# A change to a kernel

A Trainium2 kernel in raw Bass. Each change is traced through the code before it is run; then its result is given, and at the end why.

## The inputs

From the reference program:

~~~python
kernel_name = 'mk_flamingo_gated_d2_seqx_r8_3b70f5'
~~~

The reference program's inputs, by name, type and shape:

~~~text
x: float32 [32, 128, 128]
ctx_1024: float32 [32, 128, 128]
g_xattn: float32 [2]
g_ffn: float32 [2]
L0_xattn_ifgate_w: float32 [16, 384]
L0_xattn_ifgate_b: float32 [16]
L0_xattn_outnorm_w: float32 [128]
L0_ffn_W1: float32 [512, 128]
L0_ffn_b1: float32 [512]
L0_ffn_W2: float32 [128, 512]
L0_ffn_b2: float32 [128]
L1_ffn_gate_weight: float32 [8, 128]
L1_ffn_w1: float32 [8, 512, 128]
L1_ffn_b1: float32 [8, 512]
L1_ffn_w2: float32 [8, 128, 512]
L1_ffn_b2: float32 [8, 128]
~~~

## The kernel

This version passes the check below. Parts that the changes do not touch are left out, as marked.

~~~python
from contextlib import ExitStack
import concourse.bass as bass
import concourse.mybir as mybir
F32 = mybir.dt.float32
BF16 = mybir.dt.bfloat16
I32 = mybir.dt.int32
U32 = mybir.dt.uint32
ALU = mybir.AluOpType
ACT = mybir.ActivationFunctionType
AX = mybir.AxisListType.X
P = 128
B = 32
D = 128
NH, DH = 8, 16
HID = 512
NC = HID // P
E = 8
G4 = B // 4
TOK = B * P
KTH = 4 * 128 * 6
MAGIC = 12582912.0
BIG = 1e30
LN_EPS, NORM_EPS, BACKEND_EPS = 1e-5, 1e-6, 5e-5
GATE_CAP = 15.0
VW = DH + 1
# ... lines 26 to 30 left out
def program(nc, x, ctx_, g_x, g_f, if_w, if_b, on_w, a_w1, a_b1, a_w2, a_b2, gate_w, m_w1, m_b1, m_w2, m_b2, out):
    with ExitStack() as stack:
        def sb(name, shape, dt=F32):
            return stack.enter_context(nc.sbuf_tensor(name, shape, dt))
        def sem(name):
            return stack.enter_context(nc.semaphore(name))
        def dram(name, shape, dt):
            return nc.dram_tensor(name, shape, dt)
        xs = sb("xs", [P, B, D])
        cs = sb("cs", [P, B, D])
        xn_w1 = sb("xn_w1", [P, B * D])
        kT_w2 = sb("kT_w2", [P, B * D])
        A = sb("A", [P, 16384])
        Bm = sb("Bm", [P, 14848])
        slab = sb("slab", [P, 2048])
        slab2 = sb("slab2", [P, 512])
        PS = stack.enter_context(nc.psum_tensor("PS", [P, 8, 512], F32))
        xn = xn_w1[:].rearrange("p (b d) -> p b d", b=B)
        kT = kT_w2
        qT = A[:, 0:4096]
        bmask = A[:, 8192:10240].bitcast(BF16).rearrange("p (k h t) -> p k h t", k=4, h=NH)
        av = A[:, 10240:12288].rearrange("p (w g t) -> p w g t", w=2, g=G4)
        av_res = A[:, 12288:14336].rearrange("p (w g t) -> p w g t", w=2, g=G4)
        av_cut = A[:, 14336:15360].bitcast(BF16).rearrange("p (w g t) -> p w g t", w=2, g=G4)
        av_part = A[:, 15360:16384].bitcast(BF16).rearrange("p (w g t) -> p w g t", w=2, g=G4)
        vaug = Bm[:, 0:4352].rearrange("p (b w) -> p b w", b=B)
        oall = Bm[:, 4352:8704].rearrange("p (b w) -> p b w", b=B)
# ... lines 58 to 64 stand in the diff
        xqT = Bm[:, 10240:12288].bitcast(BF16)
        xT2 = Bm[:, 0:1024].rearrange("p (s t) -> p s t", s=2)
        xTsq = Bm[:, 1024:2048].rearrange("p (s t) -> p s t", s=2)
        dsq = Bm[:, 2048:6144].rearrange("p (b j) -> p b j", b=B)
        dist = Bm[:, 6144:10240].rearrange("p (b j) -> p b j", b=B)
        dring = A[:, 0:8192].rearrange("p (s r j) -> p s r j", s=2, r=RC)
        kb = A[:, 8192:16384].bitcast(BF16).rearrange("p (i j) -> p i j", i=P)
        rring = Bm[:, 0:2 * (RC + 1) * RW].rearrange("p (s r j) -> p s r j", s=2, r=RC + 1)
        o0 = 2 * (RC + 1) * RW
        r9 = Bm[:, o0:o0 + 9 * RW].rearrange("p (r j) -> p r j", r=9)
        o0 += 9 * RW
        ch_m = Bm[:, o0:o0 + 1024].rearrange("p (r j) -> p r j", r=8)
        ch_g = Bm[:, o0 + 1024:o0 + 2048].rearrange("p (r j) -> p r j", r=8)
# ... lines 78 to 95 left out
        identb = sb("identb", [P, P], BF16)
# ... lines 97 to 102 left out
        hidx = sb("hidx", [P, 8], I32)
        hidf = sb("hidf", [P, 8])
        pm = sb("pm", [P, 16])
# ... lines 106 to 111 stand in the diff
        ifb_b = sb("ifb_b", [P, 16])
        onw_b = sb("onw_b", [P, D])
        tgr = sb("tgr", [P, 4])
        tg = sb("tg", [P, 4])
        ab1_n = Bm[0:NC, 9088:9216]
        ab2_b = sb("ab2_b", [P, D])
        gw_n = Bm[0:E, 9216:9344]
        mb1_n = Bm[0:E * NC, 9344:9472]
        b2blk = sb("b2blk", [32, 4, D])
# ... lines 121 to 126 left out
        expnm = sb("expnm", [P, B, NH])
        fin = slab[:, 1280:2048].rearrange("p (k m) -> p k m", k=3)
        kslot = slab2[:, 256:512].rearrange("p (s t) -> p s t", s=2)
        qslot = slab[:, 0:512].rearrange("p (s r t) -> p s r t", s=2, r=2)
# ... lines 131 to 140 stand in the diff
        ee = sb("ee", [B, P + 4])
        rowm = sb("rowm", [B, P])
        pathm = Bm[:, 4096:8192].rearrange("p (b j) -> p b j", b=B)
        hmm = sb("hmm", [P, 2, B])
        selw = A[:, 16000:16384].bitcast(BF16).rearrange("p (k n) -> p k n", k=3)
        eT = sb("eT", [P, 2, B])
        aa_tmp = Bm[:, 10752:14848].rearrange("p (b d) -> p b d", b=B)
        wraw = slab[:, 0:1024].rearrange("p (s c) -> p s c", s=2)
        wcp = slab[:, 1024:2048].rearrange("p (s c) -> p s c", s=2)
        lg = A[:, 15360:15616].rearrange("p (b e) -> p b e", b=B)
        gts = A[:, 15616:15872].rearrange("p (b e) -> p b e", b=B)
        gtT = A[0:32, 15872:16128].rearrange("p (s t) -> p s t", s=2)
# ... lines 153 to 156 left out
        ykept = Bm[:, 0:4096].rearrange("p (e c) -> p e c", e=E)
        gbias = Bm[:, 4096:8192]
# ... lines 159 to 161 left out
        S = {n: sem(n) for n in (
            "pool_step", "dve_step", "act_step",
            "consts_made", "small_in", "b2_in", "small_turned", "small_kept", "tg_in_ready", "tg_ready",
            "csq_done", "bn_done", "ln_sqrt", "ln_done", "q_turned", "c_turned", "q_kept", "k_kept",
# ... lines 166 to 172 stand in the diff
            "x3T_turned", "x3T_kept", "dsum_done", "dsq_ready", "dist_ready", "d_out", "row_done",
            "r_out", "r9_in", "left_ready", "k_made", "k_cut", "k_out", "k_in",
            "track_done", "e_turned", "e_kept", "path_ready", "expanded", "expanded_added",
# ... lines 176 to 183 left out
        def bank(n, a=0, b=512):
            return PS[:, n, a:b]
        def bankb(n):
            return PS[:, n, 0:256].bitcast(BF16)
        def g4(ap, g):
            return ap[:, 4 * g:4 * g + 4]
        def four(ap):
# ... lines 191 to 196 stand in the diff
            if n < E:
                dst, src = four(wraw[:, n % 2, :]), m_w1[n].rearrange("(c p) d -> p c d", c=NC)
            else:
                dst, src = wraw[:, n % 2, :], m_w2[n - E]
            pool.dma_start(dst, src).then_inc(raw_in[n % 2], 16)
        def steps_out(sp, c):
            sp.wait_ge(S["k_cut"], c + 1)
            for q in range(4):
                sp.dma_start(k_dram[:, RC * c + 8 * q:RC * c + 8 * q + 8], ch_d[32 * q:32 * q + 32]).then_inc(S["k_out"], 16)
            sp.wait_ge(S["k_out"], 64 * (c + 1))
            sp.dma_start(kb[0:B, RC * c:RC * c + RC], k_dram[:, RC * c:RC * c + RC]).then_inc(S["k_in"], 16)
        def back_steps(dve, link, c):
# ... lines 209 to 220 left out
            dve.tensor_tensor(ch_d[:, :, 1:P], ch_s[:, :, 1:P], ch_s[:, :, 0:P - 1], ALU.subtract).then_inc(S["k_cut"], 1)
        block = stack.enter_context(nc.Block())
        @block.sync
        def _(sp):
            small = [(ifw_n, if_w), (ifb_b[:], if_b.partition_broadcast(P)),
                     (onw_b[:], on_w.partition_broadcast(P)),
# ... lines 227 to 229 left out
            for c in range(4):
                sp.dma_start(xs[:, 8 * c:8 * c + 8], x[8 * c:8 * c + 8].rearrange("b t d -> t b d")).then_inc(x_in[c], 16)
                sp.dma_start(cs[:, 8 * c:8 * c + 8], ctx_[8 * c:8 * c + 8].rearrange("b t d -> t b d")).then_inc(ctx_in[c], 16)
                if c == 0:
                    for dst, src in small:
                        sp.dma_start(dst, src).then_inc(S["small_in"], 16)
# ... lines 236 to 242 stand in the diff
                sp.wait_ge(S["dist_ready"], g + 1)
                sp.dma_start(d_dram[4 * g:4 * g + 4].rearrange("b i j -> i b j"), g4(dist, g)).then_inc(S["d_out"], 16)
            sp.wait_ge(S["d_out"], 16 * G4)
            for c in range(2):
                sp.dma_start(dring[0:B, c], d_dram[:, RC * c:RC * c + RC]).then_inc(d_in[c], 16)
            for c in range(NRC):
                sp.wait_ge(S["row_done"], RC * (c + 1))
                lo = 0 if c == 0 else 1
                sp.dma_start(r_dram[:, RC * c + lo:RC * c + RC + 1], rring[0:B, c % 2, lo:RC + 1]).then_inc(S["r_out"], 16)
                if c + 2 < NRC:
                    sp.dma_start(dring[0:B, c % 2], d_dram[:, RC * (c + 2):RC * (c + 3)]).then_inc(d_in[c % 2], 16)
                sp.wait_ge(S["r_out"], 16 * (c + 1))
                if c >= 1:
                    sp.wait_ge(S["left_ready"], c)
                for q in range(4):
                    rows = r_dram[:, RC * c + 8 * q:RC * c + 8 * q + 9]
                    sp.dma_start(r9[32 * q:32 * q + 32], rows).then_inc(S["r9_in"], 16)
# ... lines 260 to 262 left out
            for blk in range(2):
                sp.wait_ge(S["bias_added"], blk + 1)
                sp.dma_start(out[4 * blk:4 * blk + 4].rearrange("b t d -> t b d"), g4(xs, blk)).then_inc(S["stored"], 16)
            with sp.Fori(2, G4) as blk:
                sp.wait_ge(S["y_added"], blk * E + (E + 2))
                sp.dma_start(out[bass.ds(blk * 4, 4)].rearrange("b t d -> t b d"),
                             xs[:, bass.ds(blk * 4, 4)]).then_inc(S["stored"], 16)
            sp.wait_ge(S["stored"], 16 * G4)
        @block.gpsimd
        def _(pool):
            steps = [0]
            def link(ins):
                steps[0] += 1
                ins.then_inc(S["pool_step"], 1)
                pool.wait_ge(S["pool_step"], steps[0])
            pool.sem_inc(S["h_low_even"], 2)
            pool.memset(identf[:], 0.0)
            pool.memset(identb[:], 0.0)
            pool.memset(tri[:], 1.0)
            pool.memset(neg[:], 0.0)
            pool.memset(ones[:], 1.0)
# ... lines 284 to 289 stand in the diff
            pool.affine_select(out=identb[:], in_=identb[:], compare_op=ALU.not_equal, fill=1.0, base=0, pattern=line, channel_multiplier=-1)
            pool.affine_select(out=tri[:], in_=tri[:], compare_op=ALU.is_ge, fill=0.0, base=0, pattern=line, channel_multiplier=-1)
            pool.affine_select(out=neg[:], in_=neg[:], compare_op=ALU.is_ge, fill=-BIG, base=0, pattern=line, channel_multiplier=-1).then_inc(S["consts_made"], 1)
            for c in range(4):
                pool.wait_ge(ctx_in[c], 16)
            v4 = vaug.rearrange("p b (h w) -> p (b h) w", h=NH)
# ... lines 296 to 305 stand in the diff
            raw_load(pool, 1)
            pool.wait_ge(S["dsum_done"], G4)
            for n in range(2 * E):
                wh, wl = (w1h, w1l) if n < E else (w2h, w2l)
# ... lines 310 to 312 left out
                src = four(wcp[:, n % 2, :])
                link(pool.tensor_scalar(wh[:, n % E], src, 1.0, 0.0, ALU.mult, ALU.add))
                pool.tensor_tensor(wl[:, n % E], src, wh[:, n % E], ALU.subtract).then_inc(S["w_split"], 1)
# ... lines 316 to 333 left out
        def _(act):
            steps = [0]
            def link(ins):
                steps[0] += 1
                ins.then_inc(S["act_step"], 1)
                act.wait_ge(S["act_step"], steps[0])
            def ln(n):
                for h in range(2):
                    act.wait_ge(S["bn_done"], 2 * n + h + 1)
                    act.activation(lnt[:, 5, 16 * h:16 * h + 16], lnt[:, 4, 16 * h:16 * h + 16], ACT.Sqrt, bias=cst[:, 0:1]).then_inc(S["ln_sqrt"], 1)
            act.sem_inc(S["exp_done"], 2)
            act.sem_inc(S["o_kept"], 2)
# ... lines 346 to 350 left out
            act.activation(aa_tmp, cs[:], ACT.Square).then_inc(S["csq_done"], 1)
            ln(0)
            for g in range(G4):
                act.wait_ge(S["c_turned"], g + 1)
                act.activation(kT[:, 512 * g:512 * g + 512], bank(2 + g % 2), ACT.Copy).then_inc(S["k_kept"], 1)
            act.wait_ge(S["gates_biased"], 1)
            act.activation(pre, pre, ACT.Tanh, scale=1.0 / GATE_CAP).then_inc(S["gates_capped"], 1)
            act.wait_ge(S["gates_capped"], 1)
            link(act.activation(nlf, pre[:, :, NH:2 * NH], ACT.Exp, scale=-GATE_CAP))
# ... lines 360 to 365 stand in the diff
                    o = 2 * VW * (m % 2)
                    own = PS[:, 6 + m % 2, o:o + 4 * 7 * VW].rearrange("p (j w) -> p j w", j=4)[:, :, 0:VW]
                    act.activation(oall[:, bass.ds(g * 4 + m // 2, 1), 4 * VW * (m % 2):4 * VW * (m % 2) + 4 * VW]
                                   .rearrange("p b (j w) -> p (b j) w", j=4), own, ACT.Copy).then_inc(S["o_kept"], 1)
                for k in range(4):
                    for half in range(2):
                        u = g * 8 + (2 * k + half)
                        act.wait_ge(S["ld_ready"], u + 1)
                        act.wait_ge(S["prod_done"], u + 1)
                        act.activation(decay[:, half, :], bank(half), ACT.Exp).then_inc(S["exp_done"], 1)
# ... lines 376 to 398 stand in the diff
                for c in range(NC):
                    act.wait_ge(S["ffn1_done"], NC * nb + c + 1)
                    act.activation(hid[:, c, 512 * nb:512 * nb + 512], bank(2 + c), ACT.Gelu, scale=qs[:, 12:13],
                                   bias=small_t[:, 80 + c:81 + c]).then_inc(S["gelu_done"], 1)
            act.wait_ge(S["scale_ready"], 3)
            for nb in range(G4):
                v = hid[:, :, 512 * nb:512 * nb + 512]
                act.activation(v, v, ACT.Identity, scale=qs[:, 16:17], bias=cst[:, 2:3]).then_inc(S["h_scaled"], 1)
            ln(2)
            for g in range(G4 + 1):
                if g < G4:
# ... lines 410 to 413 left out
                    act.activation(xTsq[:, g % 2, :], bank(g % 2), ACT.Square).then_inc(S["x3T_kept"], 1)
                if g >= 1:
                    act.wait_ge(S["dsq_ready"], g)
                    act.activation(g4(dist, g - 1), g4(dsq, g - 1), ACT.Sqrt).then_inc(S["dist_ready"], 1)
            for n in range(2 * E):
# ... lines 419 to 421 left out
                act.activation(wcp[:, n % 2, :], bank(4 + n % 2), ACT.Copy).then_inc(S["raw_kept"], 1)
            ln(3)
            for g in range(G4):
# ... lines 425 to 428 left out
                act.activation(x4f[:, g % 2, :], bank(g % 2), ACT.Copy).then_inc(S["x4_kept"], 1)
            def gelu(blk, e):
                for c in range(NC):
# ... lines 432 to 434 left out
                    act.activation(hf[:, c, :], bank(c), ACT.Gelu_apprx_tanh, bias=b1).then_inc(S["h_gelu"], 1)
            def keep_y(e):
                act.wait_ge(S["y_ready"], e + 3)
                act.activation(ykept[:, e, :], bank(4 + e % 2), ACT.Copy).then_inc(S["y_added"], 1)
# ... lines 439 to 444 left out
            for e in range(1, E + 2):
                if e - 1 < G4:
                    act.wait_ge(S["gt_turned"], e)
                    act.activation(gtT[:, (e - 1) % 2, :], PS[0:32, 6, 0:P], ACT.Copy).then_inc(S["gt_kept"], 1)
                if e >= 2:
                    act.wait_ge(S["gb_done"], e - 1)
                    act.activation(gbias[:, 512 * (e - 2):512 * (e - 1)], bank(7), ACT.Copy).then_inc(S["gb_kept"], 1)
                if e < E:
                    gelu(1, e)
            with act.Fori(2, G4) as blk:
# ... lines 455 to 457 left out
        def _(dve):
            steps = [0]
            def link(ins):
                steps[0] += 1
                ins.then_inc(S["dve_step"], 1)
# ... lines 463 to 492 stand in the diff
                ts(gq[0:2, 2:4], identf[0:2, 0:2], gq[0:2, 0:1], None, ALU.mult).then_inc(S["mm_global"], 1)
                dve.wait_ge(S["mm_spread"], n + 1)
                link(dve.tensor_copy(mm[:, 2:4], bank(7, P, P + 2)))
            def affine(o):
                q = lambda k: qs[:, o + k:o + k + 1]
                link(dve.tensor_tensor(q(0), mm[:, 2:3], mm[:, 3:4], ALU.add))
                link(ts(q(1), q(0), 1.0 / 255.0, 1e-8, ALU.mult, ALU.max))
                link(dve.reciprocal(q(0), q(1)))
                link(ts(q(2), q(0), mm[:, 3:4], MAGIC, ALU.mult, ALU.add))
                link(ts(q(2), q(2), MAGIC, -128.0, ALU.subtract, ALU.add))
                link(ts(q(2), q(2), -128.0, 127.0, ALU.max, ALU.min))
                ts(q(3), q(2), -1.0, MAGIC + 127.0, ALU.mult, ALU.add)
                link(ts(q(2), q(2), -1.0, MAGIC - 128.0, ALU.mult, ALU.add))
            dve.sem_inc(S["prod_done"], 2)
# ... lines 507 to 513 stand in the diff
            ts(pidx[:, 1:2], pidx[:, 0:1], 3, 3, ALU.logical_shift_right, ALU.bitwise_and)
            ts(pidx[:, 2:3], pidx[:, 0:1], 4, 1, ALU.logical_shift_right, ALU.bitwise_and)
            ts(pidx[:, 3:4], pidx[:, 0:1], 7, None, ALU.bitwise_and)
            link(ts(pidx[:, 4:5], pidx[:, 0:1], 5, None, ALU.logical_shift_right))
            ts(pm[:, 0:1], pidx[:, 2:3], 0.0, None, ALU.is_equal)
            ts(pm[:, 1:2], pidx[:, 2:3], 1.0, None, ALU.is_equal)
            ts(pm[:, 2:3], pidx[:, 1:2], 1.0, -1.0, ALU.is_ge, ALU.mult)
            ts(pm[:, 3:4], pidx[:, 1:2], 2.0, -1.0, ALU.is_ge, ALU.mult)
            ts(pm[:, 4:5], pidx[:, 1:2], 3.0, None, ALU.is_lt)
            dve.tensor_copy(pm[:, 5:6], pidx[:, 3:4])
            for k in range(4):
                ts(pm[:, 6 + k:7 + k], pidx[:, 4:5], float(k), None, ALU.is_equal)
# ... lines 526 to 528 left out
            for k in range(4):
                ts(selb[:, k, :], ones[:], pm[:, 6 + k:7 + k], None, ALU.mult)
                ins = ts(bmask[:, k], last(hpos[:], P), pm[:, 6 + k:7 + k], None, ALU.mult)
# ... lines 532 to 537 left out
            ln(0, xs, xn, x_here)
            dve.wait_ge(S["small_turned"], 1)
            link(dve.tensor_copy(small_t[:, 0:92], bank(6, 0, 92)))
            dve.tensor_tensor(wkv[:], small_t[:, 16:32], small_t[:, 32:48], ALU.add).then_inc(S["small_kept"], 1)
            for g in range(G4):
                dve.wait_ge(S["q_turned"], g + 1)
# ... lines 544 to 551 stand in the diff
            link(dve.scalar_tensor_tensor(out=a_tok, in0=pre[:, :, 0:NH], scalar=GATE_CAP, in1=csum, op0=ALU.mult, op1=ALU.add))
            arep = A[:, 12288:13312].rearrange("p (b r h) -> p b r h", b=B, r=4)
            dve.tensor_copy(arep, a_tok.unsqueeze(2).to_broadcast([P, B, 4, NH])).then_inc(S["a_ready"], 1)
            for j in range(2):
# ... lines 556 to 561 left out
            for j in range(2):
                dve.wait_ge(S["m_turned"], j + 1)
                mtok = bank(2 + j).rearrange("p (b r h) -> p b r h", b=16, r=4)[:, :, 0, :]
                ins = dve.tensor_tensor(expnm[:, 16 * j:16 * j + 16, :], ncs[:, 16 * j:16 * j + 16, :], mtok, ALU.subtract)
# ... lines 566 to 570 left out
            link(dve.scalar_tensor_tensor(out=fl(av_res), in0=fl(av_cut), scalar=pm[:, 2:3], in1=fl(av), op0=ALU.mult, op1=ALU.add))
            link(dve.tensor_copy(fl(av_cut), fl(av_res)))
            link(dve.scalar_tensor_tensor(out=fl(av_res), in0=fl(av_cut), scalar=pm[:, 3:4], in1=fl(av_res), op0=ALU.mult, op1=ALU.add))
            link(ts(fl(av_part), fl(av_res), pm[:, 4:5], None, ALU.mult))
# ... lines 575 to 639 stand in the diff
                link(ts(v, v, qs[:, affine_x + 2:affine_x + 3], qs[:, affine_x + 3:affine_x + 4], ALU.max, ALU.min))
                ts(xq[:, 1024 * c:1024 * c + 1024], v, MAGIC, None, ALU.subtract).then_inc(S["xq_ready"], 1)
            for nb in range(G4):
                dve.wait_ge(S["gelu_done"], NC * (nb + 1))
                v = hid[:, :, 512 * nb:512 * nb + 512]
                dve.tensor_reduce(hmm[:, 0, NC * nb:NC * nb + NC], v, AX, ALU.max)
                ins = dve.tensor_reduce(hmm[:, 1, NC * nb:NC * nb + NC], v, AX, ALU.min)
            link(ins)
            dve.tensor_reduce(mm[:, 0:1], hmm[:, 0, :], AX, ALU.max)
            link(dve.tensor_reduce(mm[:, 4:5], hmm[:, 1, :], AX, ALU.min))
            ts(mm[:, 1:2], mm[:, 4:5], -1.0, None, ALU.mult).then_inc(S["mm_ready"], 1)
            spread(2)
# ... lines 652 to 655 left out
            dve.tensor_copy(qs[:, 16:17], qs[:, affine_h:affine_h + 1]).then_inc(S["scale_ready"], 1)
            def add2(nb):
                dve.wait_ge(S["ffn2_done"], nb + 1)
                dve.scalar_tensor_tensor(out=g4(xs, nb), in0=four(bank(nb % 2)), scalar=qs[:, 13:14], in1=g4(xs, nb),
                                         op0=ALU.mult, op1=ALU.add).then_inc(S["ffn2_added"], 1)
            dve.wait_ge(S["b2_added"], 1)
            for nb in range(G4):
# ... lines 663 to 665 left out
                ts(hq[:, :, 512 * nb:512 * nb + 512], v, MAGIC, None, ALU.subtract).then_inc(S["hq_ready"], 1)
# ... lines 667 to 710 left out
            for g in range(G4):
                dve.wait_ge(S["expanded"], g + 1)
                dve.scalar_tensor_tensor(out=g4(xs, g), in0=four(bank(1 + g % 2)), scalar=tg[:, 1:2], in1=g4(xs, g),
                                         op0=ALU.mult, op1=ALU.add).then_inc(S["expanded_added"], 1)
            dve.wait_ge(S["expanded_added"], G4)
            ln(3, xs, x4)
            for g in range(G4):
# ... lines 718 to 720 left out
                dve.tensor_tensor(x4l[:, w], x4f[:, g % 2, :], x4h[:, w], ALU.subtract).then_inc(S["x4_split"], 1)
# ... lines 722 to 758 left out
            def parts(blk, e):
                for c in range(NC):
# ... lines 761 to 769 left out
                    if not (isinstance(blk, int) and blk == 0) and c % 2:
                        dve.wait_ge(S["h_high"], blk * (E * NC) + (e * NC + c + 1))
                        dve.tensor_tensor(hl[:, e % 2, c, :], hf[:, c, :], hh[:, e % 2, c, :], ALU.subtract).then_inc(S["h_low_odd"], 1)
            def gated_sum(blk, e):
                dve.wait_ge(S["y_ready"], blk * E + (e + 3))
                dve.wait_ge(S["y_added"], blk * E + (e + 2))
                for k in range(4):
                    row = xs[:].rearrange("p b d -> p (b d)")[:, bass.ds(blk * 512 + k * P, P)]
# ... lines 778 to 781 left out
            def late_sum(e):
                for k in range(4):
                    if e:
                        dve.wait_ge(S["late_added"], 4 * (e - 1) + k + 1)
                    dve.scalar_tensor_tensor(out=xs[:, k, :], in0=ykept[:, e, P * k:P * k + P], scalar=gts[:, k, e:e + 1], in1=xs[:, k, :],
                                             op0=ALU.mult, op1=ALU.add).then_inc(S["late_added"], 1)
            def bias_sum(blk):
                rows = slice(512 * blk, 512 * blk + 512) if isinstance(blk, int) else bass.ds(blk * 512, 512)
                row = xs[:].rearrange("p b d -> p (b d)")[:, rows]
# ... lines 791 to 826 left out
        def _(pe):
            def spread(n):
                pe.wait_ge(S["mm_ready"], n + 1)
                pe.transpose(PS[0:2, 7, 0:P], mm[:, 0:2], identf[:]).then_inc(S["mm_turned"], 1)
                pe.wait_ge(S["mm_global"], n + 1)
                pe.matmul(bank(7, P, P + 2), ones[0:2, :], gq[0:2, 2:4], start=True, stop=True).then_inc(S["mm_spread"], 1)
            pe.sem_inc(S["sc_ready"], 4)
            pe.sem_inc(S["av_done"], 2)
# ... lines 835 to 842 left out
            for g in range(G4):
# ... lines 844 to 850 left out
                pe.wait_ge(S["ln_done"], g + 1)
                if g >= 2:
                    pe.wait_ge(S["q_kept"], g - 1)
                for k in range(4):
                    ins = pe.transpose(bank(g % 2, P * k, P * k + P), xn[:, 4 * g + k, :], identf[:])
                ins.then_inc(S["q_turned"], 1)
            pe.wait_ge(S["small_kept"], 1)
            for g in range(G4):
                pe.wait_ge(S["q_kept"], g + 1)
                pe.wait_ge(S["k_kept"], g + 1)
                for b in range(4 * g, 4 * g + 4):
                    o = bank(4, 16 * b, 16 * b + 16)
                    w = slice(P * b, P * b + P)
# ... lines 864 to 869 stand in the diff
            for j in range(2):
                for g in range(4):
                    ins = pe.transpose(bank(j, P * g, P * g + P), A[:, 12288 + P * (4 * j + g):12288 + P * (4 * j + g + 1)], identf[:])
# ... lines 873 to 881 left out
            with pe.Fori(0, G4) as g:
                def weigh(k, half):
                    u = g * 8 + (2 * k + half)
                    pe.wait_ge(S["prod_done"], u + 3)
                    pe.wait_ge(S["o_kept"], u + 1)
# ... lines 887 to 889 left out
                    ins.then_inc(S["av_done"], 1)
                for k in range(4):
                    for half in range(2):
                        u = g * 8 + (2 * k + half)
                        pe.wait_ge(S["exp_done"], u + 1)
# ... lines 895 to 898 left out
                        pe.matmul(bank(half), identb[:], rep(neg[:], 4), start=False, stop=True).then_inc(S["ld_ready"], 1)
                        pe.wait_ge(S["prod_done"], u + 1)
                        if half == 0:
                            pe.wait_ge(S["kslot_ready"], g * 4 + (k + 1))
                            pe.wait_ge(S["qslot_ready"], g * 4 + (k + 1))
                        for jj in range(2):
                            r = slice(64 * half + 32 * jj, 64 * half + 32 * jj + 32)
                            ins = pe.matmul(PS[:, 2 + 2 * half + jj, 0:256], kslot[r, k % 2, :], qslot[r, k % 2],
                                            start=True, stop=True)
                        ins.then_inc(S["sc_ready"], 1)
                        if half == 1:
                            weigh(k, 0)
# ... lines 911 to 926 stand in the diff
                    pe.wait_ge(S["xqT_kept"], nb - 1)
                for k in range(4):
                    b = 4 * nb + k
                    ins = pe.transpose(bankb(nb % 2)[:, P * k:P * k + P], xq[:, P * b:P * b + P], identb[:])
                ins.then_inc(S["xq_turned"], 1)
                pe.wait_ge(S["xqT_kept"], nb + 1)
                pe.wait_ge(S["wq_kept"], 2)
# ... lines 934 to 937 left out
            spread(2)
# ... lines 939 to 948 left out
            for g in range(G4 + 1):
                if g < G4:
                    pe.wait_ge(S["ln_done"], 2 * G4 + g + 1)
# ... lines 952 to 986 left out
            for g in range(G4 + 1):
                if g < G4:
                    pe.wait_ge(S["ln_done"], 3 * G4 + g + 1)
# ... lines 990 to 1026 left out
            def gated_bias(e):
                if e - 1 < G4:
                    if e >= 2:
                        pe.wait_ge(S["gt_kept"], e - 1)
                    pe.transpose(PS[0:32, 6, 0:P], gts[:, 4 * e - 4:4 * e, :].rearrange("p b e -> p (b e)"), identf[:]).then_inc(S["gt_turned"], 1)
# ... lines 1032 to 1082 left out
~~~

## The check

Each version is built for the chip and then run in the instruction-level simulator with its race detector on. The run must end, and the outputs must be finite and agree with the reference within bounds. A version can fail by a data race, a semaphore race, a deadlock, NaN or inf, wrong values, a read of memory that it has not written, or a refusal by the build. The simulator fills memory that was never written with NaN and refuses most reads of bytes that still belong to an earlier tile. The race detector takes semaphore waits and drains, with what follows from them, as order. Queue order serves between TensorE's matmuls and transposes, except in the row-tile case below; on another engine it does not order a compute instruction's write after an earlier compute instruction's read, whatever the distance. It also counts as data races, when nothing orders them, two engines on one PSUM bank and 32-partition quadrant, reads included; two matmuls from different row tiles of one tiling mode into one bank and quadrant; and two Pool instructions in which different Q7 cores both read or both write the same 16 partitions, the cores being counted from each operand's start partition. A wait on an engine's compute instruction covers its earlier compute instructions. Most reads of SBUF or PSUM bytes last written under another tensor's name are refused, padding included.

## Change 1, to the kernel above

~~~diff
--- before.py
+++ after.py
@@ -58,7 +58,7 @@
         decay = Bm[:, 8704:9728].rearrange("p (s c) -> p s c", s=2)
         smat = Bm[:, 9728:10752].rearrange("p (s c) -> p s c", s=2)
         mblk = Bm[:, 10752:14848].bitcast(BF16).rearrange("p (g h t) -> p g h t", g=G4, h=NH)
-        osq = A[:, 0:4096]
+        osq = A[:, 4096:8192]
         hid = A[:, 0:16384].rearrange("p (c t) -> p c t", c=NC)
         hq = Bm[:, 0:8192].bitcast(BF16).rearrange("p (c t) -> p c t", c=NC)
         xq = Bm[:, 8192:10240].bitcast(BF16)
@@ -106,6 +106,7 @@
         hneg = sb("hneg", [P, 8])
         hpos = sb("hpos", [P, 8])
         cst = sb("cst", [P, 8])
+        mhalf = sb("mhalf", [P, 32])
         bns = sb("bns", [P, B, 6])
         lnt = sb("lnt", [P, 8, B])
         ifw_n = Bm[0:16, 8704:9088]
@@ -131,10 +132,10 @@
         mm = sb("mm", [P, 24])
         gq = sb("gq", [2, 8])
         qs = sb("qs", [P, 40])
-        wtmp = Bm[:, 12288:13312]
-        w1n = Bm[:, 13312:13824]
-        w2n = Bm[:, 13824:14336]
-        wqb = Bm[:, 14336:14848].bitcast(BF16)
+        w1n = xn_w1[:, 0:512]
+        w2n = xn_w1[:, 512:1024]
+        wtmp = xn_w1[:, 1024:2048]
+        wqb = xn_w1[:, 3584:4096].bitcast(BF16)
         w1q = slab2[:, 0:256].bitcast(BF16)
         w2q = slab2[:, 256:512].bitcast(BF16).rearrange("p (c d) -> p c d", c=NC)
         aa = sb("aa", [P, B])
@@ -166,7 +167,7 @@
             "gates_summed", "gates_biased", "gates_capped", "nlf_ready", "cumsum_done", "a_ready", "a_turned",
             "m_ready", "m_turned", "m_tok_ready", "expnm_ready", "parts_ready", "mblk_ready", "vaug_ready",
             "kslot_ready", "qslot_ready", "ld_ready", "sc_ready", "exp_done", "prod_done", "av_done", "o_kept",
-            "osq_done", "osum_done", "osqrt_done",
+            "gain_ready", "norm_step", "onto_step", "osq_done", "osum_done", "x2_ready",
             "mm_ready", "mm_turned", "mm_global", "mm_spread", "scale_ready", "x_scaled", "xq_ready",
             "xq_turned", "xqT_kept", "aw_in", "w_scaled", "wq_ready", "wq_turned", "wq_kept",
             "ffn1_done", "gelu_done", "h_scaled", "hq_ready", "b2_added", "ffn2_done", "ffn2_added",
@@ -191,6 +192,8 @@
             return ap.rearrange("p (k t) -> p k t", k=4)
         def rep(ap, n):
             return ap.unsqueeze(1).to_broadcast([ap.shape[0], n, ap.shape[1]])
+        def heads(m):
+            return oall[:, bass.ds(m * 4, 4), :].rearrange("p b (h w) -> p (b h) w", h=NH)
         def last(ap, n):
             return ap.unsqueeze(2).to_broadcast([ap.shape[0], ap.shape[1], n])
         def raw_load(pool, n):
@@ -236,7 +239,7 @@
             sp.wait_ge(S["consts_made"], 1)
             for k in range(4):
                 sp.dma_start(b2blk[8 * k:8 * k + 8, k, :], m_b2).then_inc(S["b2_in"], 16)
-            sp.wait_ge(S["av_done"], 2 * B + 2)
+            sp.wait_ge(S["q_turned"], G4)
             sp.dma_start(w1n.rearrange("p (c d) -> p c d", c=NC), a_w1.rearrange("(c p) d -> p c d", c=NC)).then_inc(S["aw_in"], 16)
             sp.dma_start(w2n, a_w2).then_inc(S["aw_in"], 16)
             for g in range(G4):
@@ -284,6 +287,7 @@
             pool.iota(pidx[:, 0:1], [[0, 1]], base=0, channel_multiplier=1)
             pool.iota(hidx[:], [[1, 8]], base=0, channel_multiplier=0)
             pool.iota(iota2[:], [[2, P]], base=0, channel_multiplier=0, allow_small_or_imprecise_dtypes=True)
+            pool.memset(mhalf[:], -0.5)
             link(pool.memset(b2blk[:], 0.0))
             line = [[1, P]]
             pool.affine_select(out=identf[:], in_=identf[:], compare_op=ALU.not_equal, fill=1.0, base=0, pattern=line, channel_multiplier=-1)
@@ -296,10 +300,38 @@
             pool.memset(v4[:, :, DH:VW], 1.0)
             pool.tensor_scalar(v4[:, :, 0:DH], cs[:].rearrange("p b (h w) -> p (b h) w", h=NH), 1.0, 0.0, ALU.mult, ALU.add).then_inc(S["vaug_ready"], 1)
             pool.wait_ge(S["k_kept"], G4)
-            with pool.Fori(0, G4) as g:
-                for k in range(4):
-                    pool.wait_ge(S["sc_ready"], g * 8 + (2 * k + 2))
-                    pool.tensor_copy(kslot[:, k % 2, :], kT[:, bass.ds(g * 512 + k * P, P)]).then_inc(S["kslot_ready"], 1)
+            pool.wait_ge(S["gain_ready"], 1)
+            def slot_keys(g, k):
+                pool.wait_ge(S["sc_ready"], g * 8 + (2 * k + 2))
+                pool.tensor_copy(kslot[:, k % 2, :], kT[:, bass.ds(g * 512 + k * P, P)]).then_inc(S["kslot_ready"], 1)
+            def squares(m):
+                pool.wait_ge(S["o_kept"], m * 8 + 10)
+                o3 = heads(m)[:, :, 0:DH]
+                pool.tensor_tensor(osq[:, bass.ds(m * 512, 512)].rearrange("p (m w) -> p m w", w=DH), o3, o3, ALU.mult).then_inc(S["osq_done"], 1)
+            def onto(m):
+                def chain(ins, i):
+                    ins.then_inc(S["onto_step"], 1)
+                    pool.wait_ge(S["onto_step"], m * 3 + i)
+                pool.wait_ge(S["osum_done"], m + 1)
+                t = osq[:, bass.ds(m * 512, 512)]
+                f = fin[:, 1, bass.ds(m * 32, 32)]
+                chain(pool.tensor_tensor(f, f, mhalf[:], ALU.pow), 1)
+                chain(pool.tensor_tensor(t.rearrange("p (m w) -> p m w", w=DH), heads(m)[:, :, 0:DH], last(f, DH), ALU.mult), 2)
+                t4 = four(t)
+                chain(pool.tensor_tensor(t4, t4, rep(onw_b[:], 4), ALU.mult), 3)
+                row = xs[:, bass.ds(m * 4, 4), :]
+                pool.tensor_tensor(row, row, t4, ALU.add).then_inc(S["x2_ready"], 1)
+            for k in range(4):
+                slot_keys(0, k)
+            with pool.Fori(1, G4) as g:
+                slot_keys(g, 0)
+                slot_keys(g, 1)
+                squares(g - 1)
+                slot_keys(g, 2)
+                onto(g - 1)
+                slot_keys(g, 3)
+            squares(G4 - 1)
+            onto(G4 - 1)
             pool.wait_ge(S["scale_ready"], 2)
             pool.tensor_tensor(xs[:], xs[:], rep(ab2_b[:], B), ALU.add).then_inc(S["b2_added"], 1)
             raw_load(pool, 0)
@@ -360,6 +392,9 @@
             act.activation(nlf, nlf, ACT.Ln, bias=cst[:, 3:4]).then_inc(S["nlf_ready"], 1)
             act.wait_ge(S["m_tok_ready"], 1)
             act.activation(expnm[:], expnm[:], ACT.Exp).then_inc(S["expnm_ready"], 1)
+            act.wait_ge(S["scale_ready"], 1)
+            act.activation(wtmp[:, 0:HID], w1n, ACT.Identity, scale=qs[:, 2:3], bias=cst[:, 2:3])
+            act.activation(wtmp[:, HID:2 * HID], w2n, ACT.Identity, scale=qs[:, 3:4], bias=cst[:, 2:3]).then_inc(S["w_scaled"], 1)
             with act.Fori(0, G4) as g:
                 def keep(m):
                     act.wait_ge(S["av_done"], g * 8 + (m + 3))
@@ -376,23 +411,16 @@
                         if 2 * k + half:
                             keep(2 * k + half - 1)
                 keep(7)
-            act.wait_ge(S["o_kept"], 2 * B + 2)
-            o3 = oall.rearrange("p b (h w) -> p (b h) w", h=NH)
-            act.activation(osq.rearrange("p (m w) -> p m w", w=DH), o3[:, :, 0:DH], ACT.Square).then_inc(S["osq_done"], 1)
-            act.wait_ge(S["osum_done"], 1)
-            act.activation(fin[:, 1, :], fin[:, 1, :], ACT.Sqrt, bias=cst[:, 1:2], scale=1.0 / DH).then_inc(S["osqrt_done"], 1)
             ln(1)
-            act.wait_ge(S["scale_ready"], 1)
-            act.activation(wtmp[:, 0:HID], w1n, ACT.Identity, scale=qs[:, 2:3], bias=cst[:, 2:3])
-            act.activation(wtmp[:, HID:2 * HID], w2n, ACT.Identity, scale=qs[:, 3:4], bias=cst[:, 2:3]).then_inc(S["w_scaled"], 1)
             act.wait_ge(S["scale_ready"], 2)
             for c in range(4):
+                act.wait_ge(S["ln_done"], G4 + 2 * c + 2)
                 v = xn[:, 8 * c:8 * c + 8]
                 act.activation(v, v, ACT.Identity, scale=qs[:, 8:9], bias=cst[:, 2:3]).then_inc(S["x_scaled"], 1)
             for n in range(2):
                 act.wait_ge(S["wq_turned"], n + 1)
                 dst = w1q if n == 0 else w2q.rearrange("p c d -> p (c d)")
-                act.activation(dst, bankb(6 + n), ACT.Copy).then_inc(S["wq_kept"], 1)
+                act.activation(dst, bankb(5 + n), ACT.Copy).then_inc(S["wq_kept"], 1)
             for nb in range(G4):
                 act.wait_ge(S["xq_turned"], nb + 1)
                 act.activation(xqT[:, 512 * nb:512 * nb + 512], bankb(nb % 2), ACT.Copy).then_inc(S["xqT_kept"], 1)
@@ -463,30 +491,36 @@
                 dve.wait_ge(S["dve_step"], steps[0])
             def ts(out, a, s1, s2, op0, op1=ALU.bypass):
                 return dve.tensor_scalar(out, a, s1, s2, op0, op1)
-            def ln(n, src, dst, stats_ready=None):
+            def ln_stats(n, h):
+                w = slice(16 * h, 16 * h + 16)
+                t = lambda k: lnt[:, k, w]
+                dve.tensor_tensor(t(0), bns[:, w, 1], bns[:, w, 4], ALU.add)
+                dve.tensor_tensor(t(1), bns[:, w, 1], bns[:, w, 4], ALU.subtract)
+                link(dve.tensor_tensor(t(2), bns[:, w, 2], bns[:, w, 5], ALU.add))
+                ts(t(3), t(0), 0.5, None, ALU.mult)
+                link(dve.tensor_tensor(t(6), t(1), t(1), ALU.mult))
+                link(ts(t(6), t(6), 0.25, None, ALU.mult))
+                dve.scalar_tensor_tensor(out=t(4), in0=t(2), scalar=1.0 / D, in1=t(6), op0=ALU.mult, op1=ALU.add).then_inc(S["bn_done"], 1)
+            def ln_scales(n, h):
+                w = slice(16 * h, 16 * h + 16)
+                dve.wait_ge(S["ln_sqrt"], 2 * n + h + 1)
+                link(dve.reciprocal(lnt[:, 7, w], lnt[:, 5, w]))
+            def ln_apply(h, src, dst):
+                for b in range(16 * h, 16 * h + 16):
+                    ins = ts(dst[:, b, :], src[:, b, :], lnt[:, 3, b:b + 1], lnt[:, 7, b:b + 1], ALU.subtract, ALU.mult)
+                    if b % 4 == 3:
+                        ins.then_inc(S["ln_done"], 1)
+            def ln(n, src, dst, src_ready=None):
                 for h in range(2):
-                    w = slice(16 * h, 16 * h + 16)
                     for b in range(16 * h, 16 * h + 16):
-                        if stats_ready is not None:
-                            stats_ready(b)
+                        if src_ready is not None:
+                            src_ready(b)
                         ins = dve.bn_stats(bns[:, b, :], src[:, b, :])
                     link(ins)
-                    t = lambda k: lnt[:, k, w]
-                    dve.tensor_tensor(t(0), bns[:, w, 1], bns[:, w, 4], ALU.add)
-                    dve.tensor_tensor(t(1), bns[:, w, 1], bns[:, w, 4], ALU.subtract)
-                    link(dve.tensor_tensor(t(2), bns[:, w, 2], bns[:, w, 5], ALU.add))
-                    ts(t(3), t(0), 0.5, None, ALU.mult)
-                    link(dve.tensor_tensor(t(6), t(1), t(1), ALU.mult))
-                    link(ts(t(6), t(6), 0.25, None, ALU.mult))
-                    dve.scalar_tensor_tensor(out=t(4), in0=t(2), scalar=1.0 / D, in1=t(6), op0=ALU.mult, op1=ALU.add).then_inc(S["bn_done"], 1)
+                    ln_stats(n, h)
                 for h in range(2):
-                    w = slice(16 * h, 16 * h + 16)
-                    dve.wait_ge(S["ln_sqrt"], 2 * n + h + 1)
-                    link(dve.reciprocal(lnt[:, 7, w], lnt[:, 5, w]))
-                    for b in range(16 * h, 16 * h + 16):
-                        ins = ts(dst[:, b, :], src[:, b, :], lnt[:, 3, b:b + 1], lnt[:, 7, b:b + 1], ALU.subtract, ALU.mult)
-                        if b % 4 == 3:
-                            ins.then_inc(S["ln_done"], 1)
+                    ln_scales(n, h)
+                    ln_apply(h, src, dst)
             def spread(n):
                 dve.wait_ge(S["mm_turned"], n + 1)
                 link(dve.tensor_reduce(gq[0:2, 0:1], PS[0:2, 7, 0:P], AX, ALU.max))
@@ -507,7 +541,6 @@
             dve.sem_inc(S["y_added"], 2)
             dve.sem_inc(S["h_low_odd"], 2)
             dve.memset(cst[:, 0:1], LN_EPS)
-            dve.memset(cst[:, 1:2], NORM_EPS)
             dve.memset(cst[:, 2:3], MAGIC)
             dve.memset(cst[:, 3:4], 1.0)
             dve.wait_ge(S["consts_made"], 1)
@@ -544,8 +577,15 @@
                 dve.tensor_copy(qT[:, 512 * g:512 * g + 512], bank(g % 2)).then_inc(S["q_kept"], 1)
             dve.wait_ge(S["csq_done"], 1)
             dve.tensor_reduce(aa[:], aa_tmp, AX, ALU.add)
+            dve.wait_ge(S["aw_in"], 32)
+            dve.scalar_tensor_tensor(out=wtmp[:, 0:HID], in0=w1n, scalar=-1.0, in1=w1n, op0=ALU.mult, op1=ALU.max)
+            link(dve.scalar_tensor_tensor(out=wtmp[:, HID:2 * HID], in0=w2n, scalar=-1.0, in1=w2n, op0=ALU.mult, op1=ALU.max))
+            dve.tensor_reduce(mm[:, 0:2], wtmp.rearrange("p (w c) -> p w c", w=2), AX, ALU.max).then_inc(S["mm_ready"], 1)
             dve.wait_ge(S["gates_summed"], 1)
             dve.tensor_tensor(pre, bank(4).rearrange("p (b w) -> p b w", b=B), rep(ifb_b[:], B), ALU.add).then_inc(S["gates_biased"], 1)
+            spread(0)
+            link(ts(qs[:, 0:2], mm[:, 2:4], 1.0 / 127.0, 1e-8, ALU.mult, ALU.max))
+            dve.reciprocal(qs[:, 2:4], qs[:, 0:2]).then_inc(S["scale_ready"], 1)
             dve.wait_ge(S["cumsum_done"], 1)
             csum = bank(5, 0, B * NH).rearrange("p (b h) -> p b h", b=B)
             dve.tensor_copy(ncs, csum)
@@ -575,65 +615,91 @@
             for h in range(NH):
                 ins = ts(mblk[:, :, h, :], av_part[:, 1], hneg[:, h:h + 1], None, ALU.mult)
             ins.then_inc(S["mblk_ready"], 1)
-            with dve.Fori(0, G4) as g:
+            def weights_of(g, k, half):
+                u = g * 8 + (2 * k + half)
+                dve.wait_ge(S["exp_done"], u + 3)
+                dve.wait_ge(S["sc_ready"], u + 5)
+                dve.wait_ge(S["av_done"], u + 1)
+                dve.tensor_tensor(smat[:, half, :].rearrange("p (j c) -> p j c", j=2),
+                                  decay[:, half, :].rearrange("p (j c) -> p j c", j=2),
+                                  PS[:, 2 + 2 * half:4 + 2 * half, 0:256], ALU.mult).then_inc(S["prod_done"], 1)
+            def slot_queries(g, k):
+                dve.wait_ge(S["sc_ready"], g * 8 + (2 * k + 2))
+                for r in range(2):
+                    ins = ts(qslot[:, k % 2, r], qT[:, bass.ds(g * 512 + k * P, P)], pm[:, r:r + 1], None, ALU.mult)
+                ins.then_inc(S["qslot_ready"], 1)
+            def divisors(m):
+                f = lambda k: fin[:, k, bass.ds(m * 32, 32)]
+                dve.wait_ge(S["o_kept"], m * 8 + 10)
+                s3 = heads(m)[:, :, DH:VW]
+                chain(dve.scalar_tensor_tensor(out=f(0).unsqueeze(2), in0=s3, scalar=-1.0, in1=s3, op0=ALU.mult, op1=ALU.max), m, 1)
+                chain(dve.scalar_tensor_tensor(out=f(0), in0=f(0), scalar=4 * BACKEND_EPS,
+                                              in1=expnm[:].rearrange("p b h -> p (b h)")[:, bass.ds(m * 32, 32)],
+                                              op0=ALU.add, op1=ALU.max), m, 2)
+                dve.scalar_tensor_tensor(out=f(2), in0=f(0), scalar=NORM_EPS, in1=f(0), op0=ALU.mult, op1=ALU.mult)
+            def mean_squares(m):
+                f = lambda k: fin[:, k, bass.ds(m * 32, 32)]
+                dve.wait_ge(S["osq_done"], m + 1)
+                chain(dve.tensor_reduce(f(1), osq[:, bass.ds(m * 512, 512)].rearrange("p (m w) -> p m w", w=DH), AX, ALU.add), m, 3)
+                dve.scalar_tensor_tensor(out=f(1), in0=f(1), scalar=1.0 / DH, in1=f(2), op0=ALU.mult, op1=ALU.add).then_inc(S["osum_done"], 1)
+            def x_stats(m):
+                dve.wait_ge(S["x2_ready"], m + 1)
+                row = xs[:, bass.ds(m * 4, 4), :]
                 for k in range(4):
-                    dve.wait_ge(S["sc_ready"], g * 8 + (2 * k + 2))
-                    for r in range(2):
-                        ins = ts(qslot[:, k % 2, r], qT[:, bass.ds(g * 512 + k * P, P)], pm[:, r:r + 1], None, ALU.mult)
-                    ins.then_inc(S["qslot_ready"], 1)
-                    for half in range(2):
-                        u = g * 8 + (2 * k + half)
-                        dve.wait_ge(S["exp_done"], u + 3)
-                        dve.wait_ge(S["sc_ready"], u + 5)
-                        dve.wait_ge(S["av_done"], u + 1)
-                        dve.tensor_tensor(smat[:, half, :].rearrange("p (j c) -> p j c", j=2),
-                                          decay[:, half, :].rearrange("p (j c) -> p j c", j=2),
-                                          PS[:, 2 + 2 * half:4 + 2 * half, 0:256], ALU.mult).then_inc(S["prod_done"], 1)
-            dve.wait_ge(S["o_kept"], 2 * B + 2)
-            o3 = oall.rearrange("p b (h w) -> p (b h) w", h=NH)
-            f = lambda k: fin[:, k, :]
-            fr = f(0).unsqueeze(2)
-            link(ts(fr, o3[:, :, DH:VW], 0.25, None, ALU.mult))
-            link(dve.scalar_tensor_tensor(out=f(0), in0=f(0), scalar=-1.0, in1=f(0), op0=ALU.mult, op1=ALU.max))
-            dve.wait_ge(S["expnm_ready"], 1)
-            link(dve.tensor_tensor(f(0), f(0), expnm[:].rearrange("p b h -> p (b h)"), ALU.max))
-            link(ts(f(0), f(0), BACKEND_EPS, None, ALU.add))
-            link(dve.reciprocal(f(2), f(0)))
-            link(ts(f(0), f(2), 0.25, None, ALU.mult))
-            dve.wait_ge(S["osq_done"], 1)
-            dve.tensor_reduce(f(1), osq.rearrange("p (m w) -> p m w", w=DH), AX, ALU.add)
-            link(dve.tensor_tensor(f(2), f(0), f(0), ALU.mult))
-            dve.tensor_tensor(f(1), f(1), f(2), ALU.mult).then_inc(S["osum_done"], 1)
+                    dve.bn_stats(bns[:].rearrange("p b s -> p (b s)")[:, bass.ds(m * 24 + 6 * k, 6)],
+                                 xs[:].rearrange("p b d -> p (b d)")[:, bass.ds(m * 512 + P * k, P)])
+                dve.tensor_reduce(hmm[:, 0, bass.ds(m * 4, 4)], row, AX, ALU.max)
+                return dve.tensor_reduce(hmm[:, 1, bass.ds(m * 4, 4)], row, AX, ALU.min)
+            def chain(ins, m, i):
+                ins.then_inc(S["norm_step"], 1)
+                dve.wait_ge(S["norm_step"], m * 4 + i)
             dve.wait_ge(S["tg_ready"], 1)
             ts(onw_b[:], onw_b[:], 1.0, tg[:, 0:1], ALU.add, ALU.mult)
-            dve.wait_ge(S["osqrt_done"], 1)
-            link(dve.reciprocal(f(2), f(1)))
-            link(dve.tensor_tensor(f(0), f(0), f(2), ALU.mult))
-            link(dve.tensor_tensor(osq.rearrange("p (m w) -> p m w", w=DH), o3[:, :, 0:DH], last(f(0), DH), ALU.mult))
-            o4 = osq.rearrange("p (b d) -> p b d", b=B)
-            link(dve.tensor_tensor(o4, o4, rep(onw_b[:], B), ALU.mult))
-            link(dve.tensor_tensor(xs[:], xs[:], o4, ALU.add))
-            ln(1, xs, xn)
-            dve.wait_ge(S["aw_in"], 32)
-            dve.scalar_tensor_tensor(out=wtmp[:, 0:HID], in0=w1n, scalar=-1.0, in1=w1n, op0=ALU.mult, op1=ALU.max)
-            link(dve.scalar_tensor_tensor(out=wtmp[:, HID:2 * HID], in0=w2n, scalar=-1.0, in1=w2n, op0=ALU.mult, op1=ALU.max))
-            dve.tensor_reduce(mm[:, 0:2], wtmp.rearrange("p (w c) -> p w c", w=2), AX, ALU.max).then_inc(S["mm_ready"], 1)
-            spread(0)
-            link(ts(qs[:, 0:2], mm[:, 2:4], 1.0 / 127.0, 1e-8, ALU.mult, ALU.max))
-            dve.reciprocal(qs[:, 2:4], qs[:, 0:2]).then_inc(S["scale_ready"], 1)
-            dve.wait_ge(S["ln_done"], 2 * G4)
-            dve.tensor_reduce(mm[:, 0:1], xn_w1[:], AX, ALU.max)
-            link(dve.tensor_reduce(mm[:, 4:5], xn_w1[:], AX, ALU.min))
-            ts(mm[:, 1:2], mm[:, 4:5], -1.0, None, ALU.mult).then_inc(S["mm_ready"], 1)
-            dve.wait_ge(S["w_scaled"], 1)
-            link(ts(wtmp, wtmp, MAGIC - 127.0, MAGIC + 127.0, ALU.max, ALU.min))
-            ts(wqb, wtmp, MAGIC, None, ALU.subtract).then_inc(S["wq_ready"], 1)
+            dve.wait_ge(S["expnm_ready"], 1)
+            ts(expnm[:], expnm[:], 4.0, 4 * BACKEND_EPS, ALU.mult, ALU.add).then_inc(S["gain_ready"], 1)
+            dve.wait_ge(S["gain_ready"], 1)
+            for k in range(4):
+                slot_queries(0, k)
+                weights_of(0, k, 0)
+                weights_of(0, k, 1)
+                if k == 1:
+                    dve.wait_ge(S["w_scaled"], 1)
+                    link(ts(wtmp, wtmp, MAGIC - 127.0, MAGIC + 127.0, ALU.max, ALU.min))
+                    ts(wqb, wtmp, MAGIC, None, ALU.subtract).then_inc(S["wq_ready"], 1)
+            with dve.Fori(1, G4) as g:
+                slot_queries(g, 0)
+                weights_of(g, 0, 0)
+                weights_of(g, 0, 1)
+                divisors(g - 1)
+                slot_queries(g, 1)
+                weights_of(g, 1, 0)
+                mean_squares(g - 1)
+                weights_of(g, 1, 1)
+                for k in range(2, 4):
+                    slot_queries(g, k)
+                    weights_of(g, k, 0)
+                    weights_of(g, k, 1)
+                x_stats(g - 1).then_inc(S["norm_step"], 1)
+            divisors(G4 - 1)
+            mean_squares(G4 - 1)
+            ln_stats(1, 0)
+            link(x_stats(G4 - 1))
+            ln_stats(1, 1)
+            ln_scales(1, 0)
+            ln_scales(1, 1)
+            link(dve.tensor_tensor(hmm[:], hmm[:], rep(lnt[:, 3, :], 2), ALU.subtract))
+            link(dve.tensor_tensor(hmm[:], hmm[:], rep(lnt[:, 7, :], 2), ALU.mult))
+            link(ts(hmm[:, 1, :], hmm[:, 1, :], -1.0, None, ALU.mult))
+            dve.tensor_reduce(mm[:, 0:2], hmm[:], AX, ALU.max).then_inc(S["mm_ready"], 1)
+            ln_apply(0, xs, xn)
             spread(1)
             affine_x = 20
             affine(affine_x)
             dve.tensor_copy(qs[:, 8:9], qs[:, affine_x:affine_x + 1])
             link(dve.tensor_tensor(qs[:, 12:13], qs[:, affine_x + 1:affine_x + 2], qs[:, 0:1], ALU.mult))
             dve.tensor_tensor(ab2_b[:], ab2_b[:], tg[:, 2:3].to_broadcast([P, D]), ALU.mult).then_inc(S["scale_ready"], 1)
+            dve.wait_ge(S["wq_turned"], 2)
+            ln_apply(1, xs, xn)
             for c in range(4):
                 v = xn_w1[:, 1024 * c:1024 * c + 1024]
                 dve.wait_ge(S["x_scaled"], c + 1)
@@ -864,6 +930,7 @@
                     pe.matmul(o, qT[:, w], small_t[:, 0:16], start=True, stop=False)
                     ins = pe.matmul(o, kT[:, w], wkv[:], start=False, stop=True)
             ins.then_inc(S["gates_summed"], 1)
+            spread(0)
             pe.wait_ge(S["nlf_ready"], 1)
             pe.matmul(bank(5, 0, B * NH), tri[:], nlf.rearrange("p b h -> p (b h)"), start=True, stop=True).then_inc(S["cumsum_done"], 1)
             pe.wait_ge(S["a_ready"], 1)
@@ -911,16 +978,14 @@
                         elif k:
                             weigh(k - 1, 1)
                 weigh(3, 1)
-            spread(0)
             pe.wait_ge(S["wq_ready"], 1)
-            spread(1)
+            pe.wait_ge(S["o_kept"], 2 * B + 2)
             for n in range(2):
-                if n == 1:
-                    pe.wait_ge(S["scale_ready"], 2)
                 for c in range(NC):
                     w = slice(HID * n + P * c, HID * n + P * c + P)
-                    ins = pe.transpose(bankb(6 + n)[:, P * c:P * c + P], wqb[:, w], identb[:])
+                    ins = pe.transpose(bankb(5 + n)[:, P * c:P * c + P], wqb[:, w], identb[:])
                 ins.then_inc(S["wq_turned"], 1)
+            spread(1)
             for nb in range(G4):
                 pe.wait_ge(S["xq_ready"], nb // 2 + 1)
                 if nb >= 2:
~~~

### Trace

**Step 1. Hunks in order.**
- `osq` moves from A[0:4096] (over `qT`) to A[4096:8192].
- `mhalf` [P,32] is new.
- `w1n`, `w2n`, `wtmp` and `wqb` move from Bm into `xn_w1` at columns 0:512, 512:1024, 1024:2048 and 3584:4096.
- Semaphores: `gain_ready`, `norm_step`, `onto_step` and `x2_ready` come in, and `osqrt_done` goes.
- `heads(m)` gives four batch blocks of `oall`.
- SP loads the weights after `q_turned` 8 instead of after `av_done` 66.
- Pool fills `mhalf` and computes squares, the power, the gain and the residual add inside its key loop.
- ACT scales the weights before its loop, and loses Square and Sqrt. `x_scaled` now also waits on `ln_done`, and `wq_kept` reads banks 5 and 6.
- DVE: `ln` is split into three parts, `cst[:,1:2]` goes, and the weight maximum and `spread(0)` come early. Divisors and stats sit in the loop, and `ln_apply(1, xs, xn)` comes after the second `scale_ready`.
- PE: `spread(0)` is early, the weight transposes go to banks 5 and 6, and `spread(1)` follows them.

**Step 2. Early weights.** Does the DMA into `xn_w1[0:1024]` overtake PE's reads of `xn`? SP waits `q_turned` 8, which is the last group of transposes. DVE writes `wtmp` only after `aw_in` 32, so it inherits that order. The second absolute value is linked before the reduce, and the reduce increments `mm_ready` to 1. PE's `spread(0)` follows `gates_summed`. DVE waits for `gates_summed` and then answers `mm_turned`, so there is no cycle. ACT waits `scale_ready` 1, which covers DVE's reads of `wtmp`, and then rewrites it. DVE waits `w_scaled` 1 before clipping and writing `wqb`. All of these bytes belong to the one tensor `xn_w1`.

**Step 3. Arithmetic of the norm.** The old factor was r = 0.25/(max(0.25|s|, e) + eps), giving o·r/sqrt(r²·ss/16 + NORM_EPS). Now f(0) = max(|s| + 4eps, 4e + 4eps) = 1/r, f(2) = NORM_EPS/r² and f(1) = ss/16 + f(2). Its power -0.5 times o is the same value. `mhalf` is set before a later Pool `link`. The Trainium skill does not say whether Pool takes `ALU.pow`. The shapes [P,32] agree and every operand is in SBUF.

**Step 4. Loop, first trip g=1 (m=0).** `divisors(0)` waits `o_kept` 10: 2 from the start plus 8 from block 0. ACT's `keep(7)` of block 0 precedes its exps of block 1, and `weights_of(1,0,0)` already needs those, so this resolves. Pool issues slots (1,0) and (1,1), then `squares(0)`, which makes `osq_done` 1. `mean_squares(0)` comes after `weights_of(1,1,0)`, which needs only slot (1,1). It makes `osum_done` 1. Pool's slot (1,2) waits `sc_ready` 14, real 10, which are the units of k=0. `onto(0)` gives `x2_ready` 1 and then slot (1,3) goes out. `x_stats(0)` comes last on DVE, after products that need slot (1,3), which Pool issues after `onto(0)`. `onto(0)` depends only on `osum_done`. No cycle.

**Step 5. Middle and last trips.** At g=4, m=3: `norm_step` starts at 12, the chains wait 13, 14 and 15, and `x_stats` makes 16. `onto_step` waits 10, 11 and 12. After the loop `norm_step` is 28 and m=7 waits 29, 30 and 31. `onto_step` ends at 24, `o_kept` at 66. Each threshold needs every earlier increment, so no other increment can meet it. Pool overwrites `osq` only after `osum_done`, which covers DVE's reduce. Whether other data is live in A[4096:8192], in `fin`'s slab columns during the loop, or whether something reads `cst[:,1:2]`, lies in lines left out.

**Step 6. Stats and maximum.** `ln_stats(1,0)` reads `bns` of blocks 0..15, written by `x_stats(0..3)`. The wait for `norm_step` 29 covers them. `ln_stats(1,1)` follows `link(x_stats(G4 - 1))`. ACT's `ln(1)` waits `bn_done` 3 and 4, and DVE waits `ln_sqrt` 3 and 4. `hmm` becomes (max-mean)·rstd and -(min-mean)·rstd, so one max over [P,2,32] into `mm[:,0:2]` equals the old pair. This increments `mm_ready` to 2.

**Step 7. PSUM at the end of the loop.** PE waits `o_kept` 66 before transposing into bank 5, lately read by DVE, and bank 6, lately read by ACT. The last keep depends on the last product, so both reads are done. `spread(1)` uses bank 7 while ACT may read 5 and 6, which are different banks. PE waits `wq_kept` 2 before its matmuls that read `w1q`.

**Step 8. The split `ln_apply`: xn side.** `ln_apply(0)` overwrites columns 0:2048, where the weight readers are covered by `w_scaled` and DVE's links. `ln_apply(1)` overwrites 2048:4096, `wqb` included, after `wq_turned` 2. ACT waits `ln_done` 10, 12, 14 and 16 for its four chunks. This side holds.

**Step 9. The split `ln_apply`: xs side.** Who may write `xs` while `ln_apply(1)` reads it? DVE's order is now:
`dve.tensor_tensor(ab2_b[:], ...).then_inc(S["scale_ready"], 1)`
`dve.wait_ge(S["wq_turned"], 2)`
`ln_apply(1, xs, xn)`
The increment makes `scale_ready` 2. Pool, after `onto(G4 - 1)`, has:
`pool.wait_ge(S["scale_ready"], 2)`
`pool.tensor_tensor(xs[:], xs[:], rep(ab2_b[:], B), ALU.add).then_inc(S["b2_added"], 1)`
This writes all 32 blocks of `xs`. Formerly the whole of `ln(1, xs, xn)` preceded the second `scale_ready`, so that one wait covered every read. Now it covers only blocks 0..15.

**Step 10. Could another wait close it?** Pool's wait names no `ln_done` and no later DVE count, and the add directly follows it. DVE waits on `wq_turned`, a PE event with no dependence on `b2_added`, so the reverse order is absent as well. The 16 reads of `xs[:, 16..31, :]` and Pool's write are unordered on every schedule. Engines are ordered only by semaphores, as the Trainium skill's architecture page states. Values may suffer too, as blocks may be normalised with the bias already added, but the race comes with it.

**Step 11. Forecast.** The loop counts, the weight move and the arithmetic hold on the printed lines. Pool's power op and hidden users of A and slab remain lesser doubts. The certain fault is Pool's bias add to `xs` against DVE's late second half of the layer norm. The race detector should report a data race on `xs`.

Verdict before the run: it fails with a data race (chance of passing: 4 in 100).

### Result

The version failed with a data race.

~~~text
RaceCondition: Single-core race (core 0)
WRITE(xs) without proper synchronization with prior op READ(xs) which is DVE instruction #428, but this WRITE is only synchronized with DVE instructions through #427.
Prior Instruction I-2033 : DVE TensorScalarPtr wait:S[wq_turned]>=2 out=[dt.float32@xn_w1_set+2048:[[4096, 128], [1, 128]]] in=[dt.float32@xs_set+2048:[[4096, 128], [1, 128]], dt.float32@lnt_set+112:[[256, 128], [1, 1]], dt.float32@lnt_set+240:[[256, 128], [1, 1]]] op0=AluOpType.subtract reverse0=False op1=AluOpType.mult reverse1=False apply_transpose=False is_tensor_scalar_addr=False is_scalar_tensor_tensor=False is_tensor_tensor_scan=False negate_second_output=False 
Current Instruction I-343 :  PL TensorTensor wait:S[scale_ready]>=2 out=[dt.float32@xs_set:[[4096, 128], [1, 4096]]] in=[dt.float32@xs_set:[[4096, 128], [1, 4096]], dt.float32@ab2_b_set:[[128, 128], [0, 32], [1, 128]]] op=AluOpType.add  update:S[b2_added]++1
~~~

## Trying a fix

Step 9 found this: Pool's I-343 writes all of `xs` on `scale_ready` 2, covering DVE through #427, while read #428 is I-2033, block 16 (offset 2048) of `ln_apply(1, xs, xn)`. Pool must also wait for `ln_done` 16, the last read group.

~~~diff
--- before.py
+++ after.py
@@ -334,4 +334,5 @@
             onto(G4 - 1)
             pool.wait_ge(S["scale_ready"], 2)
+            pool.wait_ge(S["ln_done"], 2 * G4)
             pool.tensor_tensor(xs[:], xs[:], rep(ab2_b[:], B), ALU.add).then_inc(S["b2_added"], 1)
             raw_load(pool, 0)
~~~

Each layer norm increments `ln_done` eight times, so 16 comes with block 31's read. DVE reaches it after `wq_turned` 2, which needs no `b2_added`, so no cycle arises. The third layer norm's increments follow the counted ones on DVE. The early weights and split norm remain. The main risk is a later fault, in values or left-out lines, that the race hid. Chance of passing: 86 in 100.

The patched version passed the check.

The run confirms that the `ln_done` wait removes the race and that no later fault shows in this check; the patched version was not run on a chip. It cures the fault and gives up the overlap of Pool's add with `ln_apply(1, xs, xn)`. DVE's `scale_ready` increment could instead move behind that call (not run), which would hold back ACT's scaling of the first half.

## Why change 1 failed

The deciding rule is the check's: a wait on an engine's compute instruction covers that instruction and its earlier compute instructions, none later. Before the change, program order on DVE put every read of `xs` by `ln(1, xs, xn)` in front of the counted increment, and Pool's wait covered those reads. A chip is exposed too: blocks may be normalised with the bias already added, using statistics taken without it (not run).

The trace in hindsight. The trace's forecast was right, and steps 9 and 10 decided it: both hold. Step 3 left open whether Pool takes `ALU.pow`; step 5 left open hidden users of A, of the slab columns and of `cst[:,1:2]`, which rest on left-out lines. The patched version keeps all of these, so this check raises no objection to them; that settles nothing about the chip.

To carry over. When part of a pass over a buffer is moved behind a semaphore increment that used to follow the whole pass, check each engine that waits on that increment before overwriting the buffer, since its wait no longer covers the moved reads.
